# A change to a kernel

A Trainium2 kernel in raw Bass. Each change is traced through the code before it is run; then its result is given, and at the end why.

## The inputs

From the reference program:

~~~python
kernel_name = 'mk_seq_postln_d2_jaxref_r8_17c5dd'
~~~

The reference program's inputs, by name, type and shape:

~~~text
L0_attn_x: float32 [4, 512, 128]
L0_attn_Wq: float32 [128, 128]
L0_attn_bq: float32 [128]
L0_attn_Wk: float32 [128, 32]
L0_attn_bk: float32 [32]
L0_attn_Wv: float32 [128, 32]
L0_attn_bv: float32 [32]
L0_attn_ln_g: float32 [128]
L0_attn_ln_b: float32 [128]
L0_attn_Wo: float32 [128, 128]
L0_attn_bo: float32 [128]
L0_ffn_gate_w: float32 [8, 128]
L0_ffn_w1: float32 [8, 128, 704]
L0_ffn_w2: float32 [8, 704, 128]
L0_ffn_w3: float32 [8, 128, 704]
L1_attn_Wq: float32 [128, 64]
L1_attn_Wk: float32 [128, 64]
L1_attn_Wv: float32 [128, 128]
L1_ffn_W1: float32 [128, 512]
L1_ffn_b1: float32 [512]
L1_ffn_quantum_phases: float32 [512]
L1_ffn_quantum_weights_real: float32 [512]
L1_ffn_quantum_weights_imag: float32 [512]
L1_ffn_W2: float32 [512, 128]
L1_ffn_b2: float32 [128]
~~~

## The kernel

This version passes the check below. Parts that the changes do not touch are left out, as marked.

~~~python
from contextlib import ExitStack
import numpy as np
import concourse.bass as bass
from concourse import mybir
FP32 = mybir.dt.float32
FP32R = mybir.dt.float32r
BF16 = mybir.dt.bfloat16
I32 = mybir.dt.int32
ALU = mybir.AluOpType
ACT = mybir.ActivationFunctionType
AX = mybir.AxisListType
P = 128
B, S, D = 4, 512, 128
NT = S // P
H, G, HD = 4, 4, 8
NH = H * G
KV = H * HD
PARTS = 3
TERMS = PARTS * PARTS
ROWS = 96
E, FF0 = 4, 704
FULL = FF0 // P
TAIL = FF0 - FULL * P
NM = E * FF0 // P
DQ = 64
FF1 = 512
NF = FF1 // P
EPS = 1e-5
NEG = -1e30
SCALE0 = float(HD) ** -0.5
# ... lines 31 to 37 left out
MAX_GROUPS = [(qt, h0, hn) for qt, hn in ((0, 4), (1, 2), (2, 1), (3, 1)) for h0 in range(0, NH, 2 * hn)]
TILE_GROUPS = [[j for j, (qt, _, _) in enumerate(MAX_GROUPS) if qt == t] for t in range(NT)]
UNITS = [(t, kb, pair) for t in range(NT) for kb in [t] + list(range(t)) for pair in range(H // 2)]
# ... lines 41 to 44 left out
LAST_STEP = [max(n for n, (t, _) in enumerate(STEPS) if t == q) for q in range(NT)]
FIRST_UNIT = [min(n for n, (t, _, _) in enumerate(UNITS) if t == q) for q in range(NT)]
# ... lines 47 to 52 left out
X_BATCHES, X_BANKS, X_COL = ((0, 1, 2), (3,)), (7, 4), (0, 2)
NX = len(X_BATCHES)
STACK_FIRST = [("k", 0), ("k", 1)] + [("q", n) for n in range(4)]
STACK_BANKS = (4, 6, 4, 5, 6, 7)
EARLY_UNITS = 7
DOWN_BANKS = (5, 6, 7, 4)
W1_BANKS = [(0, 2, 7, 4)[m % 4] for m in range(NM)]
W3_BANKS = [(1, 3)[m % 2] if m < 8 else (3, 6, 1)[m % 3] for m in range(NM)]
W1_BEFORE = [max([k for k in range(m) if W1_BANKS[k] == W1_BANKS[m]], default=None) for m in range(NM)]
W3_BEFORE = [max([k for k in range(m) if W3_BANKS[k] == W3_BANKS[m]], default=None) for m in range(NM)]
GROUPS1 = [(0, 2), (2, 1), (3, 1)]
NB1 = len(GROUPS1)
# ... lines 65 to 71 stand in the diff
PV_AT = (3, 5, 7, 11, 11, 13, 17, 17, 19)
O_AT = (5, 9, 15)
Z_AT = (12, 18)
OUT_TILES_AT = 15
FILL = (8, 2)
LAST = B - 1
HALVES = ((0, 1), (2, 3))
TAIL_BANKS = ((0, 1, 2, 3), (5, 6, 7, 4))
TAIL_HIDDEN = ((1, 3), (4, 5))
TAIL_Y = (0, 6)
TAIL_GROUP_BANKS = (0, 5, 6)
TAIL_SOONER = {22: 0, 25: 1, 26: 2, 29: 3}
N_TAIL = 46
DOWN_PIECES = NT * E * 2
DOWN_FIRST, DOWN_SKIP = 2, (0, 11, 21)
DOWN_EARLY, DOWN_LATE = 21, 24
LN_STAGES = 4
# ... lines 89 to 95 stand in the diff
def slot(n):
    return NU - 1 - n % NU
class Chain:
    def __init__(self, eng, sem, per):
        self.eng, self.sem, self.per = eng, sem, per
    def begin(self, b):
        self.base, self.n = b * self.per, 0
    def mark(self, ins):
        self.n += 1
        ins.then_inc(self.sem, 1)
    def wait(self):
        self.eng.wait_ge(self.sem, self.base + self.n)
# ... lines 108 to 112 left out
def build(nc, x, Wq0, bq0, Wk0, bk0, Wv0, bv0, ln_g, ln_b, Wo0, bo0, gate_w, w1, w2, w3,
          Wq1, Wk1, Wv1, fW1, fb1, theta, w_real, w_imag, fW2, fb2, out):
    ctx = ExitStack()
    with ctx:
        def sb(name, shape, dt=FP32):
            return ctx.enter_context(nc.sbuf_tensor(name, shape, dt))
        def sem(name):
            return ctx.enter_context(nc.semaphore(name))
        ident = sb("ident", [P, P])
        ident_h = sb("ident_h", [P, P], BF16)
        zero_h = sb("zero_h", [P, P], BF16)
        future_h = sb("future_h", [P, 4, P], BF16)
        past_h = sb("past_h", [P, 4, P], BF16)
        before = sb("before", [P, E, E])
        wq0 = sb("wq0", [P, D])
        wk0 = sb("wk0", [P, KV])
        wv0 = sb("wv0", [P, KV])
        wo0 = sb("wo0", [P, D])
        vec_rows = sb("vec_rows", [N_VEC, P])
# ... lines 132 to 138 stand in the diff
        up_hi = [sb(f"up{n}_hi", [P, NM, P], FP32R) for n in range(2)]
        up_lo = [sb(f"up{n}_lo", [P, NM, P], FP32R) for n in range(2)]
        down = sb("down", [P, E * (FULL + 1), D])
        wq1 = sb("wq1", [P, 2, DQ])
        wk1 = sb("wk1", [P, 2, DQ])
        wv1 = sb("wv1", [P, D])
        f1 = sb("f1", [P, FF1])
        f1_hi = sb("f1_hi", [P, FF1], FP32R)
        f1_lo = sb("f1_lo", [P, FF1], FP32R)
        f2 = sb("f2", [P, NF, D])
        th = sb("th", [P, 8, NF])
        xin = sb("xin", [P, NT, D])
        xres = sb("xres", [P, NT, D])
        zT = sb("zT", [P, S])
        qparts = sb("qparts", [P, PARTS, S], BF16)
        kparts = sb("kparts", [KV, PARTS, S], BF16)
        q_head = sb("q_head", [P, NH, P], BF16)
        q_rest = sb("q_rest", [P, NH, S - P], BF16)
        kstack = sb("kstack", [P, H, S], BF16)
        vext = sb("vext", [P, NT, H, 32])
        negmax = sb("negmax", [P, NT, NH])
        nrest = sb("nrest", [P, NT, NH])
        nparts = sb("nparts", [P, NT, PARTS, NH], BF16)
        mparts = sb("mparts", [PARTS * NH, S], BF16)
# ... lines 163 to 165 left out
        stage = flat[:, 0:2 * E * FF0].rearrange("p (w e n) -> p w e n", w=2, e=E)
        staged = [(stage[:, w, :, 0:FULL * P], stage[:, w, :, FULL * P:FF0]) for w in range(2)]
        n_q, n_k = PARTS * NH * TERMS * HD // 2, PARTS * H * TERMS * HD // 2
        sel = flat[:, 2 * E * FF0:2 * E * FF0 + n_q + n_k]
        sel_q = sel[:, 0:n_q].bitcast(BF16).rearrange("p (a h r) -> p a h r", a=PARTS, h=NH)
        sel_k = sel[0:KV, n_q:n_q + n_k].bitcast(BF16).rearrange("p (a h r) -> p a h r", a=PARTS, h=H)
        uT = sb("uT", [P, NT, S])
        rest = (uT[:, 0, :], uT[0:KV, 1, :])
        rden0 = sb("rden0", [P, NT, NH])
        att = sb("att", [P, NT, D])
        attn = sb("attn", [P, NT, D])
        res1 = att
        x1 = sb("x1", [P, NT, D])
# ... lines 179 to 181 left out
        lg = sb("lg", [P, NT, E])
        lgx = sb("lgx", [P, 4, NT, E])
        cmp4 = sb("cmp4", [P, 2, NT, E, E])
        lgs = sb("lgs", [P, NT])
        cw = sb("cw", [P, NT, E])
        silu = sb("silu", [P, 3, S])
        spare = sb("spare", [P, 3])
        res = sb("res", [P, NT, D])
        x2 = sb("x2", [P, NT, D])
# ... lines 191 to 203 left out
        x3 = sb("x3", [P, NT, D])
        actT = uT
        y = sb("y", [P, NT, D])
        xT = y[:].rearrange("p t d -> p (t d)")
        carry = sb("carry", [P, 1 + NQ])
        power = sb("power", [P, NT])
        stats = [sb(f"stats{n}", [P, NT, 6]) for n in range(2)]
        mv = [sb(f"mv{n}", [P, NT, 2]) for n in range(2)]
        ln_s = [sb(f"ln_s{n}", [P, 2, NT]) for n in range(2)]
        ps = ctx.enter_context(nc.psum_tensor("ps", [P, 8, 512], FP32))
        q_scr = [nc.dram_tensor(f"q_scr{n}", (PARTS, HD, NH, w), BF16, kind="Internal").ap()
                 for n, w in enumerate((P, S - P))]
# ... lines 216 to 221 stand in the diff
        q_late_in = sem("q_late_in")
        pe_stack = sem("pe_stack")
        act_stack = sem("act_stack")
        w_warm = sem("w_warm")
        w_in = sem("w_in")
        w_out = sem("w_out")
        w_f1 = sem("w_f1")
        w_up_in = [sem(f"w_up_in{w}") for w in range(2)]
        w_down_in = sem("w_down_in")
        w_pool = sem("w_pool")
        w_zero = sem("w_zero")
        w_cleared = sem("w_cleared")
        w_dve = sem("w_dve")
# ... lines 235 to 237 left out
        w_pe = sem("w_pe")
# ... lines 239 to 311 left out
        dve_act = sem("dve_act")
        dve_y = sem("dve_y")
        ch1 = sem("ch1")
        var_z, root_z = sem("var_z"), sem("root_z")
        var_x1, root_x1 = sem("var_x1"), sem("root_x1")
        var_x2, root_x2 = sem("var_x2"), sem("root_x2")
        var_x3, root_x3 = sem("var_x3"), sem("root_x3")
        var_y, root_y = sem("var_y"), sem("root_y")
        NG = len(MAX_GROUPS)
        block = ctx.enter_context(nc.Block())
        x_v = x.rearrange("b (t p) d -> b p t d", p=P)
# ... lines 323 to 330 stand in the diff
            return (TAIL_GROUP_BANKS if final(b) else (5, 6, 5))[n]
        Q_COLS = (slice(0, P), slice(P, S))
        q_stacks = (q_head, q_rest)
        def q_tile(t):
            return q_head[:] if t == 0 else q_rest[:, :, (t - 1) * P:t * P]
        def half_cols(h):
            return slice(h * 2 * P, (h + 1) * 2 * P)
        def half_angles(h):
            return silu[:, 0:2, :].rearrange("p a (c n) -> p (a c) n", c=2) if h == 0 else ang[:, :, 2 * P:4 * P]
        def first(b):
            return isinstance(b, int) and b == 0
# ... lines 342 to 349 left out
        def _(sp):
            def load(dst, src, done=w_in):
                sp.dma_start(dst, src).then_inc(done, 16)
# ... lines 353 to 356 left out
            def restack(b):
# ... lines 358 to 370 left out
                for scr, stack in zip(q_scr, q_stacks):
                    for c in range(PARTS):
                        sp.dma_start(stack[PARTS * HD * c:PARTS * HD * (c + 1)].rearrange("p h n -> p (h n)"),
                                     scr.rearrange("a d h n -> (a d) (h n)")).then_inc(qk_in, 16)
                for c in range(PARTS):
                    for a in range(PARTS):
                        r0 = HD * (PARTS * c + a)
                        sp.dma_start(kstack[r0:r0 + HD], k_scr[c]).then_inc(qk_in, 16)
            def restack_max(b):
                sp.wait_ge(act_mrow, 1 * b + NT)
                for n, stack in enumerate(q_stacks):
                    for a in range(PARTS):
                        sp.dma_start(stack[ROWS + a:ROWS + a + 1],
                                     mparts[NH * a:NH * (a + 1), Q_COLS[n]]).then_inc(m_in[n], 16)
            def restack_max_first(t):
                sp.wait_ge(act_mrow, t + 1)
                for a in range(PARTS):
                    sp.dma_start(q_tile(t)[ROWS + a:ROWS + a + 1],
                                 mparts[NH * a:NH * (a + 1), t * P:(t + 1) * P]).then_inc(m_first[t], 16)
            def store(b):
                sp.wait_ge(dve_y, 1 * b + 1)
# ... lines 392 to 415 stand in the diff
                else:
                    sp.wait_ge(dve_qk, 1)
                sp.dma_start(q_scr[1][a].rearrange("d h n -> h d n"), qparts[:, a, Q_COLS[1]]).then_inc(q_late_out, 16)
            sp.wait_ge(q_late_out, 16 * PARTS)
            sp.wait_ge(w_zero, 2)
            sp.wait_ge(w_cleared, 1)
# ... lines 422 to 427 stand in the diff
            load(f2[:], fW2.rearrange("(f p) d -> p f d", p=P))
            sp.wait_ge(w_pool, Z_DOWN)
            for e in range(E):
                n0 = e * (FULL + 1)
                sp.dma_start(down[:, n0:n0 + FULL, :],
                             w2[e, 0:FULL * P, :].rearrange("(j p) d -> p j d", p=P)).then_inc(w_down_in, 16)
                p0 = TAIL * (e % 2)
                sp.dma_start(down[p0:p0 + TAIL, n0 + FULL, :], w2[e, FULL * P:, :]).then_inc(w_down_in, 16)
            def element(b, more):
                if not first(b):
                    if more:
# ... lines 439 to 442 left out
            element(0, True)
            for b in range(1, B - 1):
                element(b, True)
                store(b - 1)
            element(B - 1, False)
            store(B - 2)
            for h, tiles in enumerate(HALVES):
                sp.wait_ge(dve_y, LAST + h + 1)
                sp.dma_start(out_v[LAST, :, span(tiles), :], y[:, span(tiles), :]).then_inc(y_out, 16)
            sp.wait_ge(y_out, 16 * (B + 1) + 1)
        @block.gpsimd
# ... lines 454 to 470 stand in the diff
                             pattern=[[0, 4], [1, P]], channel_multiplier=-1).then_inc(w_pool, 1)
# ... lines 472 to 479 stand in the diff
                if first(b):
                    pool.wait_ge(pe_proj, 1)
                else:
                    pool.wait_ge(dve_wo, NZ * b)
                gp.tensor_tensor(xres[:], xin[:], bo_r[:].unsqueeze(1).to_broadcast([P, NT, D]),
                                 ALU.add).then_inc(x_res, 1)
            def masks(b, units):
                for n in units:
                    pool.wait_ge(act_exp, NQ * b + n + 1)
                    gp.tensor_tensor(carry[:, n + 1:n + 2], carry[:, 0:1], carry[:, 0:1], ALU.add)
                    spot = probs[:, slot(n), :].rearrange("p (a q) -> p a q", q=P)
                    gp.affine_select(out=spot, in_=spot, compare_op=ALU.is_ge, fill=0.0, base=0,
                                     pattern=[[0, 2 * G], [1, P]], channel_multiplier=-1).then_inc(pool_mask, 1)
            def root(b, n, var_done, root_done, batches=(tuple(range(NT)),), k=0):
                tiles = span(batches[k])
                pool.wait_ge(var_done, len(batches) * b + k + 1)
                gp.tensor_tensor(ln_s[n][:, 1, tiles], ln_s[n][:, 0, tiles], power[:, tiles],
                                 ALU.pow).then_inc(root_done, 1)
            def residual_x3(b):
                pool.wait_ge(pe_x3, 1 * b + 1)
                gp.tensor_tensor(x3[:], x3[:], b2_r[:].unsqueeze(1).to_broadcast([P, NT, D]),
                                 ALU.add).then_inc(pool_x3, 1)
            pool.wait_ge(w_pool, Z_CONST)
            pool.wait_ge(y_out, 1)
            gp.memset(kstack[64:P].rearrange("p h n -> p (h n)").bitcast(FP32), 0.0)
            gp.memset(q_head[64:P].rearrange("p h n -> p (h n)").bitcast(FP32), 0.0)
            gp.memset(q_rest[64:P, NH // 2:NH].rearrange("p h n -> p (h n)").bitcast(FP32), 0.0).then_inc(w_zero, 1)
            pool.wait_ge(w_zero, 1)
            gp.memset(kstack[ROWS:ROWS + PARTS].rearrange("p h n -> p (h n)").bitcast(FP32),
# ... lines 509 to 511 left out
            for w in (1, 0):
# ... lines 513 to 517 left out
                gp.dma_start(stage[:, w], (w1, w3)[w][0:E].rearrange("e d n -> d e n")).then_inc(w_up_in[w], 16)
            for n, (w, part) in enumerate(((1, 0), (1, 1), (0, 0), (0, 1))):
# ... lines 520 to 523 left out
                for e in range(low.shape[1]):
                    last = gp.tensor_tensor(low[:, e], raw[:, e], high[:, e], ALU.subtract)
# ... lines 526 to 528 left out
            gp.tensor_tensor(f1_lo[:], f1[:], f1_hi[:].bitcast(FP32), ALU.subtract).then_inc(w_lo, 1)
# ... lines 530 to 551 left out
            pool.wait_ge(w_in, 16 * N_SMALL)
# ... lines 553 to 555 left out
            def tail_root(h, var_done, root_done):
                tiles = span(HALVES[h])
                pool.wait_ge(var_done, LAST + h + 1)
                gp.tensor_tensor(ln_s[1][:, 1, tiles], ln_s[1][:, 0, tiles], power[:, tiles],
                                 ALU.pow).then_inc(root_done, 1)
            def tail_residual(h):
                tiles = span(HALVES[h])
                pool.wait_ge(pe_x3, LAST + h + 1)
                gp.tensor_tensor(x3[:, tiles, :], x3[:, tiles, :], b2_r[:].unsqueeze(1).to_broadcast([P, 2, D]),
# ... lines 565 to 574 left out
        def _(act):
            sc = nc.scalar
            def xT_out(b):
                act.wait_ge(pe_proj, 4 * b + 1)
                if not (isinstance(b, int) and b < 3):
                    act.wait_ge(y_out, 16 * (b - 2) + 1)
                sc.activation(xT, ps[:, 0, :], ACT.Copy).then_inc(act_xT, 1)
            def load_table(func, n):
                sc.activation(spare[:, n:n + 1], ident[:, 0:1], func)
            def part(b, which, a):
                dst, src, bias = ((qparts, ps[:, 1, :], bq_c), (kparts, ps[0:KV, 2, :], bk_c[0:KV]))[which]
                if a == 0:
# ... lines 587 to 589 left out
                    sc.activation(dst[:, a, :], src, ACT.Identity, bias=bias).then_inc(act_part, 1)
                else:
                    act.wait_ge(dve_part, 3 * b + which + (1 if first(b) else 2))
                    sc.activation(dst[:, a, :], rest[which], ACT.Copy).then_inc(act_part, 1)
            def max_rows(b, t=None):
                if first(b):
                    act.wait_ge(pe_mrow, t + 1)
                    sc.activation(mparts[:, t * P:(t + 1) * P], ps[0:PARTS * NH, ROW_BANKS[t], 0:P],
                                  ACT.Copy).then_inc(act_mrow, 1)
                else:
                    act.wait_ge(pe_mrow, 1 * b + NT)
                    sc.activation(mparts[:], ps[0:PARTS * NH, 0, :], ACT.Copy).then_inc(act_mrow, 1)
            def exps(b, n):
# ... lines 603 to 610 left out
                sc.activation(probs[:, slot(n), :].rearrange("p (a n) -> p a n", a=2),
                              ps[:, pair:pair + 2, :], ACT.Exp, scale=SCALE0).then_inc(act_exp, 1)
            def zT_out(b, k):
                tiles = Z_BATCHES[k]
                act.wait_ge(pe_z, NZ * b + k + 1)
                sc.activation(zT[:, columns(tiles)], ps[:, Z_BANKS[k], columns(tiles, 0)], ACT.Identity, bias=lnb_c,
                              scale=lng_c).then_inc(act_zT, 1)
            def x1_hi_out(b, k):
# ... lines 619 to 622 left out
                sc.activation(x1_hi[:, columns(tiles)], ps[:, X_BANKS[k], columns(tiles, X_COL[k])],
                              ACT.Copy).then_inc(act_x1hi, 1)
            def x1T_out(b, k):
                tiles = X_BATCHES[k]
                act.wait_ge(dve_x1lo, NX * b + k + 1)
                sc.activation(x1T[:, columns(tiles)], ps[:, X_BANKS[k], columns(tiles, X_COL[k])],
                              ACT.Copy).then_inc(act_x1T, 1)
            def gate_tanh(b):
                act.wait_ge(dve_lg, 2 * b + 2)
                sc.activation(lgx[:, 3], lgx[:, 2], ACT.Tanh).then_inc(act_gate, 1)
            def silus(b, m):
# ... lines 634 to 636 left out
                sc.activation(silu[:, m % 3, :], ps[:, W1_BANKS[m], :], ACT.Silu).then_inc(act_silu, 1)
            def qk1_out(b):
                act.wait_ge(pe_x2, 4 * b + 2)
                sc.activation(q1[:], ps[:, 6, :], ACT.Copy).then_inc(act_qk1, 1)
                act.wait_ge(pe_x2, 4 * b + 3)
                sc.activation(k1a[:], ps[:, 5, :], ACT.Copy).then_inc(act_qk1, 1)
                sc.activation(k1b[64:P, :], ps[64:P, 5, :], ACT.Copy).then_inc(act_qk1, 1)
            def v1_out(b):
                act.wait_ge(pe_x2, 4 * b + 4)
                sc.activation(four[:, 1, :], ps[:, 6, :], ACT.Copy).then_inc(act_v1, 1)
            def exp1(b, n):
# ... lines 648 to 652 left out
                for t in range(t0, t0 + nt):
                    w = (t + 1) * P
                    last = sc.activation(prob1[n][:, col:col + w], ps[:, bank1(b, n), col:col + w], ACT.Exp,
# ... lines 656 to 659 left out
            def x3_out(b):
                act.wait_ge(pe_x3, 1 * b + 1)
                sc.activation(x3_hi[:], ps[:, 6, :], ACT.Copy).then_inc(act_x3, 1)
            def hidden1_out(b, f):
                act.wait_ge(pe_h1, NF * b + f + 1)
                sc.activation(actT[:, f, :], ps[:, 5 + f % 2, :], ACT.Identity, bias=fb1_c[:, f:f + 1])
                sc.activation(ang[:, f, :], ps[:, 5 + f % 2, :], ACT.Identity, bias=th[:, 0, f:f + 1],
                              scale=0.1 / TWO_PI).then_inc(act_h1, 1)
            def sines(b, f):
                act.wait_ge(dve_ang, NF * b + f + 1)
                sc.activation(ang[:, f, :], ang[:, f, :], ACT.Sin, scale=TURN).then_inc(act_sin, 1)
# ... lines 671 to 681 stand in the diff
            act.wait_ge(w_zero, 2)
            act.wait_ge(w_cleared, 1)
            highs = ((1, 0), (1, 1), (0, 0), (0, 1))
            for n, (which, part_of) in enumerate(STACK_FIRST):
                act.wait_ge(pe_stack, n + 1)
                if which == "k":
                    dst = kstack[0:TERMS * HD, 2 * part_of:2 * part_of + 2, :]
                    made = ps[0:TERMS * HD, STACK_BANKS[n]:STACK_BANKS[n] + 2, :]
                else:
                    dst = q_head[0:TERMS * HD, G * part_of:G * (part_of + 1), :]
                    made = ps[0:TERMS * HD, STACK_BANKS[n], :].rearrange("p (h n) -> p h n", n=P)
                sc.activation(dst, made, ACT.Copy).then_inc(act_stack, 1)
            for n, (w, piece) in enumerate(highs):
                if n == 1:
                    max_rows(0, 0)
                if n == 2:
                    act.wait_ge(w_dve, W_TURNS)
                    sc.activation(th[:, 4:6, :], th[:, 2:4, :], ACT.Sin, scale=TURN).then_inc(w_act, 1)
                    load_table(ACT.Exp, 1)
                act.wait_ge(w_up_in[w], 16)
                sc.activation(up_parts(up_hi[w])[piece], staged[w][piece], ACT.Copy).then_inc(w_hi, 1)
            act.wait_ge(w_f1, 16)
            sc.activation(f1_hi[:], f1[:], ACT.Copy).then_inc(w_hi, 1)
            def element(b, more, back):
# ... lines 706 to 729 left out
                if more:
                    xT_out(b + 1)
# ... lines 732 to 763 left out
            def tail_qk1_out(h):
                c, (_, q_bank, k_bank, _) = half_cols(h), TAIL_BANKS[h]
                act.wait_ge(pe_x2, 4 * LAST + 4 * h + 2)
                sc.activation(q1[:, c], ps[:, q_bank, 0:2 * P], ACT.Copy).then_inc(act_qk1, 1)
                act.wait_ge(pe_x2, 4 * LAST + 4 * h + 3)
                sc.activation(k1a[:, c], ps[:, k_bank, 0:2 * P], ACT.Copy).then_inc(act_qk1, 1)
                sc.activation(k1b[64:P, c], ps[64:P, k_bank, 0:2 * P], ACT.Copy).then_inc(act_qk1, 1)
            def tail_v1_out(h):
                act.wait_ge(pe_x2, 4 * LAST + 4 * h + 4)
                sc.activation(four[:, 1, half_cols(h)], ps[:, TAIL_BANKS[h][3], 0:2 * P], ACT.Copy).then_inc(act_v1, 1)
            def tail_x3_out(h):
                act.wait_ge(pe_x3, LAST + h + 1)
                sc.activation(x1_hi[:, half_cols(h)], ps[:, TAIL_BANKS[h][2], 0:2 * P], ACT.Copy).then_inc(act_x3, 1)
            def tail_hidden_out(h, f):
                act.wait_ge(pe_h1, NF * (LAST + h) + f + 1)
                made = ps[:, TAIL_HIDDEN[h][f % 2], 0:2 * P]
                sc.activation(half_angles(h)[:, f, :], made, ACT.Identity, bias=th[:, 0, f:f + 1],
                              scale=0.1 / TWO_PI)
                sc.activation(actT[:, f, half_cols(h)], made, ACT.Identity, bias=fb1_c[:, f:f + 1]).then_inc(act_h1, 1)
            def tail_sines(h, f):
                act.wait_ge(dve_ang, NF * (LAST + h) + f + 1)
                a = half_angles(h)[:, f, :]
                sc.activation(a, a, ACT.Sin, scale=TURN).then_inc(act_sin, 1)
            def tail_rectify(h, f):
                dst = actT[:, f, half_cols(h)]
                act.wait_ge(dve_act, NF * (LAST + h) + f + 1)
                sc.activation(dst, dst, ACT.Relu).then_inc(act_relu, 1)
# ... lines 791 to 794 left out
            sc.activation(probT1[0][:, 0:3 * P], ps[:, bank1(LAST, 0), 0:3 * P], ACT.Copy).then_inc(act_pT, 1)
            act.wait_ge(pe_x2, 4 * LAST + 4 + 1)
            sc.activation(x2T[:, half_cols(1)], ps[:, TAIL_BANKS[1][0], 0:2 * P], ACT.Copy).then_inc(act_x2T, 1)
# ... lines 798 to 825 left out
        def _(pe):
            mm, tr = nc.tensor.matmul, nc.tensor.transpose
            def split3(dst, hi, lo, vhi, vlo):
                mm(dst, hi, vhi, start=True, stop=False)
                mm(dst, hi, vlo, start=False, stop=False)
                return mm(dst, lo, vhi, start=False, stop=True)
            def cols(t):
                return slice(t * P, (t + 1) * P)
            def project(b):
                pe.wait_ge(x_in, 16 * b + 16)
                for t in range(NT):
                    last = tr(ps[:, 0, cols(t)], xin[:, t, :], ident[:])
                last.then_inc(pe_proj, 1)
            def project_qk(b, which):
                pe.wait_ge(act_xT, 1 * b + 1)
                dst, w = ((ps[:, 1, :], wq0), (ps[0:KV, 2, :], wk0))[which]
                mm(dst, w[:], xT, start=True, stop=True).then_inc(pe_proj, 1)
            def project_v(b):
                for t in range(NT):
                    last = mm(ps[:, 3, KV * t:KV * (t + 1)], xT[:, cols(t)], wv0[:], start=True, stop=True)
                last.then_inc(pe_proj, 1)
            def keep_clock(n, bank):
                for _ in range(n):
                    mm(ps[:, bank, 0:P], ident[:], ident[:], start=True, stop=True)
            def scores_for_max(b, j):
# ... lines 851 to 858 left out
                for half in range(2):
                    bank = ps[:, pair + half, 0:hn * n].rearrange("p (h n) -> p h n", h=hn)
                    mm(bank[:, :, qt * P:n], ident_h[:], future_h[:, 0:hn, :], start=True, stop=False,
                       skip_group_check=True)
                    for k in range(hn):
                        h = h0 + half * hn + k
                        last = mm(bank[:, k, :], q_tile(qt)[0:ROWS, h, :], kstack[0:ROWS, h % H, 0:n],
                                  start=False, stop=True, skip_group_check=True)
                last.then_inc(pe_max, 1)
            def stack_first(n):
                which, part_of = STACK_FIRST[n]
                if n == 0:
                    pe.wait_ge(dve_qk, 2)
                    pe.wait_ge(w_sel, 7)
                if n >= 2:
                    pe.wait_ge(act_stack, 1 + (n - 2) // 2)
                if which == "k":
                    for i in range(2):
                        for a in range(PARTS):
                            last = mm(ps[0:TERMS * HD, STACK_BANKS[n] + i, :], sel_k[:, a, 2 * part_of + i, :],
                                      kparts[:, a, :], start=(a == 0), stop=(a == PARTS - 1))
                else:
                    for i in range(G):
                        for a in range(PARTS):
                            last = mm(ps[0:TERMS * HD, STACK_BANKS[n], cols(i)], sel_q[:, a, G * part_of + i, :],
                                      qparts[:, a, 0:P], start=(a == 0), stop=(a == PARTS - 1))
                last.then_inc(pe_stack, 1)
            def transpose_max(b, t=None):
                if first(b):
# ... lines 888 to 894 left out
                    mm(ps[0:PARTS * NH, ROW_BANKS[t], 0:P], nparts[:, t].rearrange("p a h -> p (a h)"), ident_h[:],
                       start=True, stop=True).then_inc(pe_mrow, 1)
                else:
                    pe.wait_ge(dve_mrow, 1 * b + NT)
                    for t in range(NT):
                        last = mm(ps[0:PARTS * NH, 0, cols(t)], nparts[:, t].rearrange("p a h -> p (a h)"),
                                  ident_h[:], start=True, stop=True)
                    last.then_inc(pe_mrow, 1)
            def exact_unit(b, n):
# ... lines 904 to 923 left out
                for i in range(2):
                    h = 2 * heads + i
                    bank = ps[:, pair + i, :].rearrange("p (g q) -> p g q", g=G)
                    if masked:
                        mm(bank, ident_h[:], past_h[:], start=True, stop=False, skip_group_check=True)
                    last = mm(bank, kstack[:, h, cols(kb)], q_tile(t)[:, h::H, :], start=not masked, stop=True,
                              skip_group_check=True)
                last.then_inc(pe_unit, 1)
            def values(b, n):
# ... lines 933 to 950 left out
                for h in range(H):
                    last = mm(ps[32 * h:32 * h + 32, PV_BANKS[t], :], vext[:, kb, h, :],
# ... lines 953 to 955 left out
            def transpose_o(b, t):
                pe.wait_ge(dve_uT, NT * b + t + 1)
                for g in range(G):
                    last = tr(ps[:, PV_BANKS[t], cols(g)], uT[:, t, cols(g)], ident[:])
                last.then_inc(pe_o, 1)
            def transpose_z(b, k):
                pe.wait_ge(dve_z, NZ * b + k + 1)
                for i, t in enumerate(Z_BATCHES[k]):
                    last = tr(ps[:, Z_BANKS[k], cols(i)], attn[:, t, :], ident[:])
                last.then_inc(pe_z, 1)
            def project_out(b, k):
                nt = len(Z_BATCHES[k])
                pe.wait_ge(act_zT, NZ * b + k + 1)
                for i, t in enumerate(Z_BATCHES[k]):
                    last = mm(ps[:, Z_BANKS[k], cols(nt + i)], zT[:, cols(t)], wo0[:], start=True, stop=True)
                last.then_inc(pe_out, 1)
            def transpose_x1(b, k):
                pe.wait_ge(dve_x1, NZ * b + (2, 3)[k])
                for i, t in enumerate(X_BATCHES[k]):
                    last = tr(ps[:, X_BANKS[k], cols(X_COL[k] + i)], x1[:, t, :], ident[:])
                last.then_inc(pe_x1, 1)
            def gate(b):
                pe.wait_ge(act_x1T, NX * b + NX)
                for t in range(NT):
                    last = mm(ps[:, 4, E * t:E * (t + 1)], x1T[:, cols(t)], gateT, start=True, stop=True)
# ... lines 981 to 1000 left out
            def experts_down(b, n):
                t, e, half = n // (2 * E), n // 2 % E, n % 2
                if t == 0:
                    e, half = n % E, n // E
                if n == 0:
                    pe.wait_ge(dve_hid, NM * b + OUT_AT + 2)
                elif n == E:
                    pe.wait_ge(dve_hid, NM * (b + 1))
                for j in ((0, 1, 2), (3, 4, 5))[half]:
                    last = mm(ps[:, DOWN_BANKS[t], cols(e)], hidT[:, EXPERT_TILES[e][j], cols(t)],
                              down[:, e * (FULL + 1) + j, :], start=(e == 0 and j == 0),
                              stop=(j == FULL), skip_group_check=True)
                if e == E - 1 and half:
                    last.then_inc(pe_down, 1)
            def project1(b, k):
                if k == 0:
                    pe.wait_ge(dve_x2, 1 * b + 1)
                    for t in range(NT):
                        last = tr(ps[:, 5, cols(t)], x2[:, t, :], ident[:])
                    last.then_inc(pe_x2, 1)
                elif k == 1:
                    pe.wait_ge(dve_x2T, 1 * b + 1)
                    for bank, w in ((6, wq1), (5, wk1)):
                        mm(ps[:, bank, :], w[:].rearrange("p a d -> p (a d)"), x2T[:], start=True,
                           stop=True).then_inc(pe_x2, 1)
                else:
                    pe.wait_ge(dve_q1, 1 * b + 1)
                    for t in range(NT):
                        last = mm(ps[:, 6, cols(t)], x2T[:, cols(t)], wv1[:], start=True, stop=True)
                    last.then_inc(pe_x2, 1)
            def scores1(b, n):
# ... lines 1032 to 1043 left out
                for t in range(t0, t0 + nt):
                    w = (t + 1) * P
                    dst = ps[:, bank1(b, n), col:col + w]
                    mm(dst, q1[:, cols(t)], k1a[:, 0:w], start=True, stop=False)
                    mm(dst, q1[:, cols(t)], k1b[:, 0:w], start=False, stop=False)
                    last = mm(dst[:, t * P:w], ident_h[:], future_h[:, 0, :], start=False, stop=True)
                    col += w
                last.then_inc(pe_s1, 1)
            def transpose_p1(b, n):
                t0, nt = GROUPS1[n]
                pe.wait_ge(act_p1, NB1 * b + n + 1)
                for k in range(sum(t + 1 for t in range(t0, t0 + nt))):
                    last = tr(ps[:, bank1(b, n), cols(k)], prob1[n][:, cols(k)], ident[:])
                last.then_inc(pe_pT, 1)
            def values1(b, n):
# ... lines 1059 to 1066 left out
                for t in range(t0, t0 + nt):
                    for kb in range(t + 1):
                        last = mm(ps[:, bank1(b, n), cols(t - t0)], probT1[n][:, cols(k)], v1[:, kb, :],
# ... lines 1070 to 1072 left out
            def transpose_x3(b):
                pe.wait_ge(dve_x3, 1 * b + 1)
                for t in range(NT):
                    last = tr(ps[:, 6, cols(t)], x3[:, t, :], ident[:])
# ... lines 1077 to 1081 left out
                    pe.wait_ge(act_h1, NF * b + f - 1)
                split3(ps[:, 5 + f % 2, :], f1_hi[:, cols(f)], f1_lo[:, cols(f)],
                       x3_hi[:], x3_lo[:]).then_inc(pe_h1, 1)
            def output1(b, f):
                if f == 0:
                    pe.wait_ge(act_h1, NF * b + 3)
                pe.wait_ge(act_relu, NF * b + f + 1)
                for t in range(NT):
                    last = mm(ps[:, 5, cols(t)], actT[:, f, cols(t)], f2[:, f, :], start=(f == 0 and t == 0),
                              stop=(f == NF - 1), skip_group_check=True)
                if f == NF - 1:
                    last.then_inc(pe_y, 1)
# ... lines 1094 to 1110 stand in the diff
                pe.wait_ge(dve_part, 3)
                pe.wait_ge(act_stack, 4)
                scores_for_max(0, TILE_GROUPS[0][0])
                stack_first(5)
                pe.wait_ge(act_stack, 6)
                scores_for_max(0, TILE_GROUPS[0][1])
                pe.wait_ge(q_late_in, 16 * PARTS)
                for k, j in enumerate(TILE_GROUPS[1]):
                    scores_for_max(0, j)
                    if k == 1:
                        transpose_max(0, 0)
                for k, j in enumerate(TILE_GROUPS[2]):
# ... lines 1123 to 1128 left out
                for k, j in enumerate(TILE_GROUPS[3]):
# ... lines 1130 to 1166 left out
            def element(b, more, back):
# ... lines 1168 to 1170 left out
                else:
                    pieces = iter(range(DOWN_EARLY))
                    for _ in range(DOWN_FIRST):
# ... lines 1174 to 1236 left out
                if first(b):
                    pe.wait_ge(w_in, 16 * N_SMALL)
                    pe.wait_ge(w_down_in, 16 * 2 * E)
# ... lines 1240 to 1243 left out
            def tail_x2T(h):
                pe.wait_ge(dve_x2, LAST + h + 1)
                for i, t in enumerate(HALVES[h]):
                    last = tr(ps[:, TAIL_BANKS[h][0], cols(i)], x2[:, t, :], ident[:])
                last.then_inc(pe_x2, 1)
            def tail_qk(h):
# ... lines 1250 to 1253 left out
                for bank, w in ((TAIL_BANKS[h][1], wq1), (TAIL_BANKS[h][2], wk1)):
                    mm(ps[:, bank, 0:2 * P], w[:].rearrange("p a d -> p (a d)"), x2T[:, half_cols(h)], start=True,
                       stop=True).then_inc(pe_x2, 1)
            def tail_v(h):
                for i, t in enumerate(HALVES[h]):
                    last = mm(ps[:, TAIL_BANKS[h][3], cols(i)], x2T[:, cols(t)], wv1[:], start=True, stop=True)
                last.then_inc(pe_x2, 1)
            def tail_x3T(h):
                pe.wait_ge(dve_x3, LAST + h + 1)
                for i, t in enumerate(HALVES[h]):
                    last = tr(ps[:, TAIL_BANKS[h][2], cols(i)], x3[:, t, :], ident[:])
# ... lines 1265 to 1272 left out
            def tail_output(h, f):
                pe.wait_ge(act_relu, NF * (LAST + h) + f + 1)
                for i, t in enumerate(HALVES[h]):
                    last = mm(ps[:, TAIL_Y[h], cols(i)], actT[:, f, cols(t)], f2[:, f, :], start=(f == 0 and i == 0),
# ... lines 1277 to 1323 left out
        def _(dve):
# ... lines 1325 to 1365 left out
            def part_rest(b, which, a):
                dst, src, bias = ((qparts, ps[:, 1, :], bq_c), (kparts, ps[0:KV, 2, :], bk_c[0:KV]))[which]
# ... lines 1368 to 1374 left out
            def values_in(b):
# ... lines 1376 to 1378 left out
                ve.tensor_tensor(vext[:, :, :, 0:HD],
                                 ps[:, 3, 0:NT * KV].rearrange("p (t h d) -> p t h d", t=NT, h=H),
                                 bv_r[:].rearrange("p (a h d) -> p a h d", a=1, h=H).to_broadcast([P, NT, H, HD]),
# ... lines 1382 to 1403 left out
            def divide(b, t):
                dve.wait_ge(pe_o, NT * b + t + 1)
                heads = ps[:, PV_BANKS[t], :].rearrange("p (h c) -> p h c", c=32)
                front.link(ve.reciprocal(rden0[:, t, :], heads[:, :, HD]))
                ve.tensor_tensor(att[:, t, :].rearrange("p (h c) -> p h c", c=HD), heads[:, :, 0:HD],
                                 rden0[:, t, :].unsqueeze(2).to_broadcast([P, NH, HD]),
# ... lines 1410 to 1440 left out
            def gate_choice(b, k):
                other = lg[:].unsqueeze(2).to_broadcast([P, NT, E, E])
                own = lg[:].unsqueeze(3).to_broadcast([P, NT, E, E])
                if k == 0:
                    dve.wait_ge(pe_gate, 1 * b + 1)
                    ve.tensor_copy(lg[:].rearrange("p t e -> p (t e)"), ps[:, 4, 0:NT * E]).then_inc(dve_lg, 1)
# ... lines 1447 to 1452 left out
                if k == 2:
                    front.mark(ve.tensor_tensor(cmp4[:, 1].rearrange("p t e j -> p t (e j)"),
                                                cmp4[:, 1].rearrange("p t e j -> p t (e j)"),
                                                before[:].rearrange("p e j -> p (e j)").unsqueeze(1)
                                                .to_broadcast([P, NT, E * E]), ALU.mult))
# ... lines 1458 to 1467 left out
                elif k == 8:
                    ve.tensor_tensor(lgx[:, 2], lg[:], lgs[:].unsqueeze(2).to_broadcast([P, NT, E]),
# ... lines 1470 to 1480 left out
            def mix(b, tiles):
# ... lines 1482 to 1484 left out
                for e in range(E):
                    for t in tiles:
# ... lines 1487 to 1489 left out
                        ins = ve.scalar_tensor_tensor(res[:, t, :], ps[:, DOWN_BANKS[t], e * D:(e + 1) * D],
                                                      cw[:, t, e:e + 1], src[:, t, :], ALU.mult, ALU.add)
                    if e < E - 1:
# ... lines 1493 to 1533 left out
            def attend1(b, n):
# ... lines 1535 to 1538 left out
                for t in range(t0, t0 + nt):
                    last = ve.scalar_tensor_tensor(res[:, t, :], ps[:, bank1(b, n), (t - t0) * D:(t - t0 + 1) * D],
# ... lines 1541 to 1573 left out
            def prepare(half):
                k = [1 if half == 0 else W_TURNS]
                def step(ins):
                    k[0] += 1
                    ins.then_inc(w_dve, 1)
                    dve.wait_ge(w_dve, k[0])
                if half == 0:
                    step(ve.tensor_scalar(th[:, 6, :], theta_c, 1.0 / TWO_PI, None, ALU.mult))
                    step(ve.tensor_scalar(th[:, 6, :], th[:, 6, :], ROUND, ROUND, ALU.add, ALU.subtract))
                    step(ve.scalar_tensor_tensor(th[:, 7, :], th[:, 6, :], -PI_C1, theta_c, ALU.mult, ALU.add))
                    step(ve.scalar_tensor_tensor(th[:, 7, :], th[:, 6, :], -PI_C2, th[:, 7, :], ALU.mult, ALU.add))
                    step(ve.tensor_scalar(th[:, 7, :], th[:, 7, :], 1.0 / TWO_PI, 0.5, ALU.mult, ALU.min))
                    step(ve.tensor_scalar(th[:, 2, :], th[:, 7, :], -0.5, None, ALU.max))
                    step(ve.tensor_scalar(th[:, 7, :], th[:, 2, :], 0.25, None, ALU.add))
                    step(ve.tensor_scalar(th[:, 6, :], th[:, 7, :], ROUND, ROUND, ALU.add, ALU.subtract))
                    step(ve.tensor_tensor(th[:, 3, :], th[:, 7, :], th[:, 6, :], ALU.subtract))
                    assert k[0] == W_TURNS
                else:
                    dve.wait_ge(w_act, 1)
                    step(ve.tensor_tensor(th[:, 6, :], th[:, 5, :], w_real_c, ALU.mult))
                    step(ve.tensor_tensor(th[:, 7, :], th[:, 4, :], w_imag_c, ALU.mult))
# ... lines 1595 to 1622 stand in the diff
                prev = b - 1
                front.begin(b)
                if first(b):
                    firsts.begin(0)
                    for t in range(NT):
                        for k, j in enumerate(TILE_GROUPS[t]):
                            maxima(b, j)
                            for late, at in ((1, 4), (2, 1)):
                                if (t, k) == (late + 1, at):
                                    max_parts(b, firsts, TILE_GROUPS[late][-1] + 1, slice(late, late + 1))
                        if t == 0:
                            max_parts(b, firsts, TILE_GROUPS[t][-1] + 1, slice(0, 1))
# ... lines 1635 to 1729 left out
            def tail_mix(t):
# ... lines 1731 to 1733 left out
                for e in range(E):
                    ins = ve.scalar_tensor_tensor(res[:, t, :], ps[:, DOWN_BANKS[t], e * D:(e + 1) * D],
# ... lines 1736 to 1743 left out
            def tail_qk_halves(h):
                c, (_, q_bank, k_bank, _) = half_cols(h), TAIL_BANKS[h]
# ... lines 1746 to 1839 left out
def kernel(**inputs):
# ... lines 1841 to 1848 left out
    args.append(nc.dram_tensor("out_0", (B, S, D), FP32, kind="ExternalOutput").ap())
# ... lines 1850 to 1852 left out
~~~

## The check

Each version is built for the chip and then run in the instruction-level simulator with its race detector on. The run must end, and the outputs must be finite and agree with the reference within bounds. A version can fail by a data race, a semaphore race, a deadlock, NaN or inf, wrong values, a read of memory that it has not written, or a refusal by the build. The simulator fills memory that was never written with NaN and refuses most reads of bytes that still belong to an earlier tile.

## Change 1, to the kernel above

~~~diff
--- before.py
+++ after.py
@@ -65,7 +65,8 @@
 EXPERT_TILES = [[FULL * e + j for j in range(FULL)] + [E * FULL + e // 2] for e in range(E)]
 W_TURNS = 10
 N_WARM = 24
-N_HOLD = 30
+N_WAIT = 12
+N_HOLD = 16
 N_FRONT = 26
 N_BACK = 24
 X1, S1, T1, V1, A1 = (6, 8, 10), (11, 12, 19), (15, 16), (17,), (13, 14)
@@ -89,7 +90,7 @@
 X3_EARLY = 3
 OUT_AT = 17
 SIN_AT = 8
-N_VEC = 4 * NF + E + 4
+N_VEC = 4 * NF + E + 2
 def up_parts(tile):
     return (tile[:, 0:E * FULL, :].rearrange("p (e n) c -> p e (n c)", e=E),
             tile[:, E * FULL:NM, :].rearrange("p m (e c) -> p (m e) c", e=2))
@@ -132,7 +133,9 @@
         vecs = sb("vecs", [P, N_VEC])
         theta_c, w_real_c, w_imag_c, fb1_c = (vecs[:, NF * n:NF * (n + 1)] for n in range(4))
         gateT = vecs[:, 4 * NF:4 * NF + E]
-        bq_c, lng_c, lnb_c, bk_c = (vecs[:, 4 * NF + E + n:4 * NF + E + n + 1] for n in range(4))
+        lng_c, lnb_c = (vecs[:, 4 * NF + E + n:4 * NF + E + n + 1] for n in range(2))
+        bqk = sb("bqk", [P, 2])
+        bq_c, bk_c = bqk[:, 0:1], bqk[:, 1:2]
         bv_r = sb("bv_r", [P, KV])
         bo_r = sb("bo_r", [P, D])
         b2_r = sb("b2_r", [P, D])
@@ -216,6 +219,7 @@
         k_scr = nc.dram_tensor("k_scr", (PARTS, HD, H, S), BF16, kind="Internal").ap()
         w_first = sem("w_first")
         w_qk = sem("w_qk")
+        w_bias = sem("w_bias")
         w_v = sem("w_v")
         w_sel = sem("w_sel")
         q_late_out = sem("q_late_out")
@@ -323,8 +327,8 @@
         out_v = out.rearrange("b (t p) d -> b p t d", p=P)
         def row(ap, n):
             return ap.rearrange("(a n) -> a n", a=1).to_broadcast([P, n])
-        N_FIRST, N_SMALL = 9, 7
-        Z_DOWN, Z_CONST = 2, 9
+        N_FIRST, N_SMALL = 7, 7
+        Z_IDENT, Z_IDENT_H, Z_DOWN, Z_CONST = 3, 4, 5, 10
         def final(b):
             return isinstance(b, int) and b == B - 1
         def bank1(b, n):
@@ -392,24 +396,20 @@
                 sp.dma_start(out_v[bass.ds(b, 1)].rearrange("a p t d -> p (a t) d"), y[:]).then_inc(y_out, 16)
             load_x(0)
             load(wq0[:], Wq0, w_qk)
+            load(bq_c, bq0.rearrange("(p a) -> p a", a=1), w_bias)
             load(wk0[:], Wk0, w_qk)
+            load(bk_c[0:KV], bk0.rearrange("(p a) -> p a", a=1), w_bias)
+            load(wv0[:], Wv0, w_v)
+            load(bv_r[:], row(bv0, KV), w_v)
             sp.wait_ge(w_pool, 1)
             load(vec_rows[4 * NF:4 * NF + E, :], gate_w[0:E, :], w_first)
-            for n, v in enumerate((bq0, ln_g, ln_b, bk0)):
+            for n, v in enumerate((ln_g, ln_b)):
                 k = 4 * NF + E + n
                 load(vec_rows[k:k + 1, 0:v.shape[0]], v.rearrange("(a n) -> a n", a=1), w_first)
             for n, v in enumerate((theta, w_real, w_imag, fb1)):
                 load(vec_rows[NF * n:NF * (n + 1), :], v.rearrange("(f p) -> f p", p=P), w_first)
-            load(wv0[:], Wv0, w_v)
-            load(bv_r[:], row(bv0, KV), w_v)
             load(bo_r[:], row(bo0, D), w_out)
             load(wo0[:], Wo0, w_out)
-            load(f1[:], fW1, w_f1)
-            load(b2_r[:], row(fb2, D))
-            load(wv1[:], Wv1)
-            for half in range(2):
-                load(wq1[:, half, :], Wq1)
-                load(wk1[:, half, :], Wk1)
             for a in range(PARTS):
                 if a < PARTS - 1:
                     sp.wait_ge(act_part, 2 * a + 1)
@@ -422,6 +422,12 @@
             for c in range(PARTS):
                 sp.dma_start(q_rest[PARTS * HD * c:PARTS * HD * (c + 1)].rearrange("p h n -> p (h n)"),
                              q_scr[1].rearrange("a d h n -> (a d) (h n)")).then_inc(q_late_in, 16)
+            load(f1[:], fW1, w_f1)
+            load(b2_r[:], row(fb2, D))
+            load(wv1[:], Wv1)
+            for half in range(2):
+                load(wq1[:, half, :], Wq1)
+                load(wk1[:, half, :], Wk1)
             for t in range(NT):
                 restack_max_first(t)
             load_x(1)
@@ -454,17 +460,19 @@
         def _(pool):
             gp = nc.gpsimd
             gp.memset(vec_rows[:], 0.0).then_inc(w_pool, 1)
+            gp.memset(ident[:], 0.0).then_inc(w_pool, 1)
+            pool.wait_ge(w_pool, 2)
+            gp.affine_select(out=ident[:], in_=ident[:], compare_op=ALU.not_equal, fill=1.0, base=0,
+                             pattern=[[-1, P]], channel_multiplier=1).then_inc(w_pool, 1)
+            pool.wait_ge(w_pool, Z_IDENT)
+            gp.tensor_copy(ident_h[:], ident[:]).then_inc(w_pool, 1)
             gp.memset(down[:, FULL::FULL + 1, :], 0.0).then_inc(w_pool, 1)
-            pool.wait_ge(w_pool, 1)
-            gp.memset(ident[:], 0.0)
             gp.memset(future_h[:], 0.0)
             gp.memset(past_h[:], 0.0)
             gp.memset(before[:], 1.0)
             gp.memset(carry[:], 0.0)
             gp.memset(vext[:], 0.0).then_inc(w_pool, 1)
-            pool.wait_ge(w_pool, 3)
-            gp.affine_select(out=ident[:], in_=ident[:], compare_op=ALU.not_equal, fill=1.0, base=0,
-                             pattern=[[-1, P]], channel_multiplier=1).then_inc(w_pool, 1)
+            pool.wait_ge(w_pool, 6)
             gp.affine_select(out=future_h[:], in_=future_h[:], compare_op=ALU.is_ge, fill=NEG, base=0,
                              pattern=[[0, 4], [-1, P]], channel_multiplier=1).then_inc(w_pool, 1)
             gp.affine_select(out=past_h[:], in_=past_h[:], compare_op=ALU.is_ge, fill=NEG, base=0,
@@ -472,8 +480,6 @@
             gp.affine_select(out=before[:], in_=before[:], compare_op=ALU.is_gt, fill=0.0, base=0,
                              pattern=[[1, E], [-1, E]], channel_multiplier=0).then_inc(w_pool, 1)
             gp.memset(vext[:, :, :, HD:HD + 1], 1.0).then_inc(w_pool, 1)
-            pool.wait_ge(w_pool, 4)
-            gp.tensor_copy(ident_h[:], ident[:]).then_inc(w_pool, 1)
             gp.memset(power[:], -0.5)
             gp.memset(spare[:, 2:3], 0.0).then_inc(y_out, 1)
             def residual_x(b):
@@ -671,11 +677,21 @@
             def rectify(b, f):
                 act.wait_ge(dve_act, NF * b + f + 1)
                 sc.activation(actT[:, f, :], actT[:, f, :], ACT.Relu).then_inc(act_relu, 1)
-            xT_out(0)
+            act.wait_ge(w_pool, Z_IDENT)
             sc.activation(q_rest[64:P, 0:NH // 2].rearrange("p h n -> p (h n)").bitcast(FP32),
                           ident[64:P, 0:1].to_broadcast([64, NH // 4 * (S - P)]), ACT.Copy,
                           scale=0.0).then_inc(w_cleared, 1)
-            act.wait_ge(w_dve, 1)
+            act.wait_ge(w_sel, 1)
+            act.wait_ge(w_pool, Z_IDENT_H)
+            a = PARTS - 1
+            sc.activation(sel_q[:, a].rearrange("p h (c a d) -> p h c a d", c=PARTS, a=PARTS)[:, :, :, a, :],
+                          ident_h[:].rearrange("p (h d) -> p h d", h=NH).unsqueeze(2)
+                          .to_broadcast([P, NH, PARTS, HD]), ACT.Copy).then_inc(w_sel, 1)
+            sc.activation(sel_k[:, a].rearrange("p h (c a d) -> p h c a d", c=PARTS, a=PARTS)[:, :, a, :, :],
+                          ident_h[0:KV, 0:KV].rearrange("p (h d) -> p h d", h=H).unsqueeze(2)
+                          .to_broadcast([KV, H, PARTS, HD]), ACT.Copy).then_inc(w_sel, 1)
+            xT_out(0)
+            act.wait_ge(w_bias, 16 * 2)
             for a in range(2):
                 for which in range(2):
                     part(0, which, a)
@@ -1094,17 +1110,22 @@
             pe.wait_ge(w_warm, 1)
             for _ in range(N_WARM):
                 mm(ps[:, 7, 0:P], zero_h[:], zero_h[:], start=True, stop=True)
-            pe.wait_ge(w_pool, Z_CONST)
+            def fill(n):
+                for _ in range(n):
+                    mm(ps[:, 7, 0:P], zero_h[:], zero_h[:], start=True, stop=True)
+            pe.wait_ge(w_pool, Z_IDENT)
             project(0)
+            fill(N_WAIT)
             pe.wait_ge(w_qk, 16 * 2)
             project_qk(0, 0)
-            pe.wait_ge(w_first, 16 * N_FIRST)
-            tr(ps[:, 5, 0:N_VEC], vec_rows[:], ident[0:N_VEC, 0:N_VEC]).then_inc(w_pe, 1)
             project_qk(0, 1)
             pe.wait_ge(w_v, 32)
             project_v(0)
-            for _ in range(N_HOLD):
-                mm(ps[:, 7, 0:P], zero_h[:], zero_h[:], start=True, stop=True)
+            fill(N_WAIT)
+            pe.wait_ge(w_first, 16 * N_FIRST)
+            tr(ps[:, 5, 0:N_VEC], vec_rows[:], ident[0:N_VEC, 0:N_VEC]).then_inc(w_pe, 1)
+            pe.wait_ge(w_pool, Z_CONST)
+            fill(N_HOLD)
             def first_tiles():
                 for n in range(5):
                     stack_first(n)
@@ -1595,28 +1616,29 @@
                     step(ve.tensor_tensor(th[:, 6, :], th[:, 6, :], th[:, 7, :], ALU.add))
                     step(ve.scalar_tensor_tensor(th[:, 0, :], fb1_c, 0.1 / TWO_PI, th[:, 2, :], ALU.mult, ALU.add))
                     step(ve.scalar_tensor_tensor(th[:, 1, :], th[:, 6, :], 0.1, w_imag_c, ALU.mult, ALU.mult))
-            def selectors():
-                ve.memset(sel[:], 0.0).then_inc(w_sel, 1)
-                dve.wait_ge(w_sel, 1)
-                dve.wait_ge(w_pool, Z_CONST)
-                for a in range(PARTS):
-                    ve.tensor_copy(sel_q[:, a].rearrange("p h (c a d) -> p h c a d", c=PARTS, a=PARTS)[:, :, :, a, :],
-                                   ident_h[:].rearrange("p (h d) -> p h d", h=NH).unsqueeze(2)
-                                   .to_broadcast([P, NH, PARTS, HD])).then_inc(w_sel, 1)
-                    ve.tensor_copy(sel_k[:, a].rearrange("p h (c a d) -> p h c a d", c=PARTS, a=PARTS)[:, :, a, :, :],
-                                   ident_h[0:KV, 0:KV].rearrange("p (h d) -> p h d", h=H).unsqueeze(2)
-                                   .to_broadcast([KV, H, PARTS, HD])).then_inc(w_sel, 1)
+            def selectors(a):
+                ve.tensor_copy(sel_q[:, a].rearrange("p h (c a d) -> p h c a d", c=PARTS, a=PARTS)[:, :, :, a, :],
+                               ident_h[:].rearrange("p (h d) -> p h d", h=NH).unsqueeze(2)
+                               .to_broadcast([P, NH, PARTS, HD])).then_inc(w_sel, 1)
+                ve.tensor_copy(sel_k[:, a].rearrange("p h (c a d) -> p h c a d", c=PARTS, a=PARTS)[:, :, a, :, :],
+                               ident_h[0:KV, 0:KV].rearrange("p (h d) -> p h d", h=H).unsqueeze(2)
+                               .to_broadcast([KV, H, PARTS, HD])).then_inc(w_sel, 1)
             firsts = Chain(dve, ch_first, (NT - 1) * PARTS)
             ve.memset(zero_h[:], 0.0).then_inc(w_warm, 1)
-            selectors()
-            dve.wait_ge(w_first, 16 * N_FIRST)
-            dve.wait_ge(w_pe, 1)
-            ve.tensor_copy(vecs[:], ps[:, 5, 0:N_VEC]).then_inc(w_dve, 1)
-            dve.wait_ge(w_dve, 1)
+            ve.memset(sel[:], 0.0).then_inc(w_sel, 1)
+            dve.wait_ge(w_sel, 1)
+            dve.wait_ge(w_pool, Z_IDENT_H)
+            for a in range(PARTS - 1):
+                selectors(a)
+            dve.wait_ge(w_bias, 16 * 2)
             part_rest(0, 0, 1)
             part_rest(0, 1, 1)
             part_rest(0, 0, 2)
             part_rest(0, 1, 2)
+            dve.wait_ge(w_pe, 1)
+            ve.tensor_copy(vecs[:], ps[:, 5, 0:N_VEC]).then_inc(w_dve, 1)
+            dve.wait_ge(w_dve, 1)
+            dve.wait_ge(w_pool, Z_CONST)
             values_in(0)
             prepare(0)
             def element(b, more, has_back):
~~~

### Trace

Step 1. The hunks, in order.
- Constants: `N_WAIT = 12` is new and `N_HOLD` goes 30 to 16.
- `N_VEC` goes from 24 to 22 (4*4 + 4 + 2).
- `vecs` keeps theta, w_real, w_imag, fb1, gate, ln_g, ln_b. New buffer `bqk` [128, 2] holds `bq_c`, `bk_c`.
- New semaphore `w_bias`.
- `N_FIRST` is 7; `Z_IDENT, Z_IDENT_H, Z_DOWN, Z_CONST = 3, 4, 5, 10`.
- SP: direct bias loads, wv0/bv_r earlier, two vec rows fewer.
- SP: f1, b2_r, wv1, wq1, wk1 loads moved after the q_rest restack.
- Pool: ident and ident_h first, then down and the other constants.
- ACT: waits on ident, clears q_rest, builds selector a=2, then `xT_out(0)`; `act.wait_ge(w_dve, 1)` becomes `w_bias` 32.
- PE: starts on `Z_IDENT`; the vec_rows transpose into bank 5 moves after `project_v(0)`; fills in bank 7.
- DVE: selectors 0 and 1 only; the four `part_rest` calls now precede the copy of bank 5 into `vecs`.

Step 2. Pool counts. vec_rows memset gives 1, ident memset 2, the affine_select on ident 3, the ident_h copy 4, `down` 5, vext memset 6. Then future_h 7, past_h 8, before 9, vext ones 10. These match 3, 4, 5, 10. ident is read by the affine_select after `pool.wait_ge(w_pool, 2)` and by the copy after `Z_IDENT`. The mask memsets without increments sit before the vext memset on the same queue, and `pool.wait_ge(w_pool, 6)` precedes the selects. SP's first vec_rows load waits for 1, which the vec_rows memset supplies. Nothing is off here.

Step 3. Row layout. Rows 0 to 15 carry the four 4-row vectors, 16 to 19 the gate, 20 ln_g, 21 ln_b. Loads on `w_first`: 1 + 2 + 4 = 7 = `N_FIRST`. `lng_c` is column 20 and `lnb_c` column 21, inside 22 columns. Consistent.

Step 4. Bias bytes. `load(bq_c, ...)` writes 128 partitions of column 0; `load(bk_c[0:KV], ...)` writes partitions 0 to 31 of column 1. The readers use `bias=bq_c` and `bk_c[0:KV]`. ACT and DVE both wait `w_bias` 32, the full sum of two DMAs, so neither can pass with one in flight. No unwritten byte is read.

Step 5. Selectors. The DVE memset brings `w_sel` to 1. ACT waits for that 1, and its own increments can come only afterwards, so the first wait has one possible source. DVE adds 4 (a=0,1) and ACT adds 2 (a=2), total 7, and `stack_first(0)` waits for 7, which needs all. The a=2 slice is disjoint from a=0 and a=1. Both ACT copies go SBUF to SBUF with four-dimensional bf16 patterns, and ident_h is covered by `Z_IDENT_H`. Closed by `pe.wait_ge(w_sel, 7)`.

Step 6. Could moved loads deadlock? SP, after the first x and weight loads, waits `w_pool` 1, then `act_part` 1 and 3, then `dve_qk` 1. ACT's `part` needs `w_bias`, issued before those waits, and `pe_proj`, whose x and wq0 loads are also earlier. PE's project_v needs `w_v` 32, issued early; its transpose needs `w_first`, issued before the loop. ACT needs `w_f1` only after the stack copies, and the f1 load waits on `w_zero`, `w_cleared` and `q_late_out`, none of which the printed lines tie to f1. `w_in` still receives b2_r, wv1, four halves and f2, which is 7. No cycle appears.

Step 7. PE's early banks. `project(0)` writes bank 0 after `Z_IDENT` and `x_in`. Fills write bank 7 from zero_h, after `w_warm`. Bank 1 holds q, bank 2 k, bank 3 v. All are written once before their readers, which wait on `pe_proj` or `act_part` style counts; a few of those lines are left out. `values_in(0)` writes vext after DVE's new `Z_CONST` wait, so the vext memsets are ordered.

Step 8. Readers of `vecs`. theta_c is read on DVE after `dve.wait_ge(w_dve, 1)`. ACT's `th` reads wait `w_dve` at W_TURNS = 10 (1 plus 9 steps). lng_c in `zT_out` comes after `pe_z`, downstream of later DVE work. These hold.

Step 9. Bank 5 has two uses at the start. PE writes `ps[:, 5, 0:N_VEC]` with the transpose and increments `w_pe`; DVE reads it with `ve.tensor_copy(vecs[:], ps[:, 5, 0:N_VEC])`. `STACK_BANKS = (4, 6, 4, 5, 6, 7)`, so `stack_first(3)` writes `ps[0:72, 5, ...]`, columns 0 to 511. What puts the DVE read before this write?

Step 10. PE's waits up to that write: after the transpose, `Z_CONST` and 16 fills. n=0: `pe.wait_ge(dve_qk, 2)` and `w_sel` 7. n=1: none. n=2 and n=3: `act_stack` >= 1. `dve_qk` is 1 when the third q part exists (SP waits on 1 before sending `qparts[:, 2]`) and 2 when the third k part does, since `stack_first(0)` reads all three parts of kparts. The increment lines are left out, but the counts fit `part_rest(0, 0, 2)` and `part_rest(0, 1, 2)`. In the previous order the bank 5 copy stood before all four `part_rest` calls, so `dve_qk` 2 also covered it. Now it follows `part_rest(0, 1, 2)`, so 2 is reached without it.

Step 11. Does `act_stack` 1 carry it? Before that increment ACT waits `w_pool`, `w_sel` 1, `w_bias`, `pe_proj`, `dve_part` 1 and 2 (q and k remainders), `w_zero` 2, `w_cleared` 1, `pe_stack` 1. The first-element `dve_part` values 1 and 2 come from `part_rest(.., 1)`, before the copy. The old `act.wait_ge(w_dve, 1)` is removed, and `w_dve` W_TURNS is awaited only after the stack copies. `w_zero` comes from Pool memsets; no printed line there waits on DVE. `w_sel` 7 predates the copy too.

Step 12. The wait that would cover it is `pe.wait_ge(dve_part, 3)`, the value from `values_in(0)`, which follows the copy on DVE. It stands after the loop `for n in range(5): stack_first(n)`, so it comes after n=3. Thus the copy's read of bank 5 and the write by `stack_first(3)` are unordered: write after read on the same bytes, partitions 0 to 71, columns 0 to 21. The Trainium skill's PSUM page also calls a TensorE write and a VectorE read on one bank and quadrant at once a collision. Usually the copy would be early, since the transpose precedes fills and three stacks, so values might survive; the ordering is still missing.

Step 13. Weighing. Counts, layout, selectors and bias loads hold. The exposed place is bank 5, where the copy moved behind the last increment PE relies on. No schedule supplies an edge from it to `stack_first(3)`. The forecast is a data race reported on PSUM bank 5, ahead of any numeric effect.

Verdict before the run: it fails with a data race (chance of passing: 10 in 100).

### Result

The version failed with a data race.

~~~text
PsumBankConflict: PSUM bank conflict (core 0): PE WRITE(ps) and the earlier DVE READ(ps) both use PSUM bank 5, partitions 0-31, and nothing orders them: the earlier instruction is DVE instruction #11 and engine PE is only synchronized with DVE instructions through #10.
Prior Instruction I-4304 : DVE TensorCopy wait:S[w_pe]>=1 out=[dt.float32@vecs_set:[[22, 128], [1, 22]]] in=[dt.float32@ps_set+2560:[[4096, 128], [1, 22]]]  update:S[w_dve]++1
Current Instruction I-1405 :  PE Matmult out=[dt.float32@ps_set+2560:[[4096, 72], [1, 512]]] in=[dt.bfloat16@kparts_set:[[1536, 32], [1, 512]], dt.bfloat16@hidT_set+14792:[[22528, 32], [1, 72]]] start_tensor_calc=True stop_tensor_calc=False tile_size=(32, 128) tile_position=(0, 0) 
~~~

## Trying a fix

Steps 9 to 12 found the uncovered read, but the message names an earlier writer than `stack_first(3)`. `ps_set+2560` is bank 5 (5 * 512), and the 72-by-512 output with `kparts` moving is `stack_first(0)` with `i` = 1, bank `STACK_BANKS[0] + 1`. The DVE read is #11, the copy into `vecs`, 22 columns wide. PE is synchronized only through #10, likely the last `part_rest`, by `dve_qk` 2. Moving that copy behind the four `part_rest` calls set this off. The repair must order it before n = 0; a wait at n = 3 comes too late. `w_dve` 1 is its own increment.

~~~diff
--- before.py
+++ after.py
@@ -887,4 +887,5 @@
                     pe.wait_ge(dve_qk, 2)
                     pe.wait_ge(w_sel, 7)
+                    pe.wait_ge(w_dve, 1)
                 if n >= 2:
                     pe.wait_ge(act_stack, 1 + (n - 2) // 2)
~~~

The wait puts the bank 5 copy before `stack_first(0)` and so before n = 3 too. Later `w_dve` increments follow the copy through DVE's own wait for 1, so the count is unambiguous. No cycle appears: the copy needs `w_pe`, whose transpose PE issues earlier, and the `part_rest` calls do not depend on the stacks. The remaining risk is a second fault in the reordered start-up that this conflict hid, perhaps behind a left-out line. Chance of passing: 86 in 100.

The patched version passed the check.

The run confirms that `pe.wait_ge(w_dve, 1)` before the first stack matmul clears the reported conflict and that no second fault was hidden; it was not run on a chip. The patch cures the fault. It gives up overlapping the copy with the bank 4 matmuls of `stack_first(0)`; the wait could stand just before `i` = 1, so the try's "must order it before n = 0" asked for more than the fault needs. That `part_rest` does not depend on the stacks rests on left-out lines.

## Why change 1 failed

The deciding rule, from the message and the PSUM page of the Trainium skill: accesses by two engines to one bank and quadrant need an order. In the passing kernel the copy stood before all four `part_rest` calls, so PE's wait for `dve_qk` 2 covered it. In the changed version DVE issues two memsets, four selector copies and four `part_rest` calls before the copy; with the copy as #11, #10 is the last `part_rest`. On the chip an overlap raises `PSUM_COLLISION` and can spoil the read; a late copy would also take stack data into `vecs`. Harm depends on timing.

The trace in hindsight. The forecast of a data race on bank 5 was right. Step 10, with step 12, decided it: `dve_qk` 2 no longer covers the copy.
- Step 9, "Bank 5 has two uses at the start": there are three, because `stack_first(0)` with `i` = 1 writes bank 4 + 1 = 5, before `stack_first(3)` does.

Step 11's `act_stack` search was therefore beside the reported pair. Steps 10 and 12 rested on left-out increment lines for `dve_qk` and `dve_part`; "synchronized with DVE instructions through #10" supports the first.

To carry over. When a PSUM read is moved later on its engine, check which increment the next writer of that bank waits for and whether the read still precedes it. List every writer of the bank, including indices formed as a table entry plus a loop variable.
